# A change to a kernel

A Trainium2 kernel in raw Bass. Each change is traced through the code before it is run; then its result is given, and at the end why.

## The inputs

From the reference program:

~~~python
kernel_name = 'mk_prb_d1_jaxref_r4_5e4d83'
~~~

The reference program's inputs, by name, type and shape:

~~~text
L0_attn_x: float32 [2, 1024, 512]
L0_attn_Wq: float32 [512, 512]
L0_attn_Wk: float32 [512, 512]
L0_attn_Wv: float32 [512, 512]
L0_attn_Wg: float32 [512, 512]
L0_attn_Wo: float32 [512, 512]
L0_attn_gamma: float32 [512]
L0_attn_beta: float32 [512]
L0_ffn_up_kernel: float32 [512, 2048]
L0_ffn_up_bias: float32 [2048]
L0_ffn_down_kernel: float32 [2048, 512]
L0_ffn_down_bias: float32 [512]
~~~

## The kernel

This version passes the check below.

~~~python
from contextlib import ExitStack
import numpy as np
import concourse.bass as bass
from concourse import mybir
from concourse.alu_op_type import AluOpType as ALU
F32 = mybir.dt.float32
F16 = mybir.dt.float16
BF16 = mybir.dt.bfloat16
I32 = mybir.dt.int32
U16 = mybir.dt.uint16
U8 = mybir.dt.uint8
ACT = mybir.ActivationFunctionType
AX = mybir.AxisListType
P = 128
B, L, D, H = 2, 1024, 512, 16
HD = D // H
F = 4 * D
DT, FT = D // P, F // P
HPT = P // HD
C = 32
TB = 256
TG = B * TB
G = L // TB
NT = TG // P
NCH, CB = TG // C, TB // C
EPS = 1e-5
WS = 1024.0
LEAST = 2.0 ** -28
QB = 32
QW = 1024
EXPONENT = 0x7F800000
LEAST_EXPONENT = float(int(np.float32(1e-30).view(np.int32)) & EXPONENT)
PARTS = {"Ad": 2, "Al": 4, "U": 2, "Y": 4}
LARGE = [("W", j) for j in range(NT)] + [("up", 0)]
for _f in range(1, FT):
    LARGE += [("up", _f), ("dn", _f - 1)]
LARGE += [("dn", FT - 1)]
AFTER = [("C0", 0, 0)] + [(kind, dt, p) for kind, dts in (
    ("Ad", (0, 1)), ("C1", (0,)), ("Al", (0, 1)), ("C2", (0,)), ("U", (0, 1)), ("Ad", (2, 3)), ("X0", (0,)),
    ("Al", (2, 3)), ("U", (2, 3)), ("S", (0,)), ("X1", (0,)), ("Y", (0, 1, 2, 3))) for dt in dts for p in range(PARTS.get(kind, 1))]
def schedule():
    items, rest = [], list(AFTER)
    for n, large in enumerate(LARGE):
        items.append((*large, 0))
        if n < START:
            continue
        left = len(LARGE) - n
        todo = sum(kind in PARTS for kind, _, _ in rest)
        outputs = bool(rest) and all(kind == "Y" for kind, _, _ in rest)
        if outputs and n < OUTPUTS_FROM:
            continue
        count = -(-todo // left) if outputs else 2
        while rest and count and not (rest[0][0] == "Y" and not outputs):
            item = rest.pop(0)
            items.append(item)
            count -= item[0] in PARTS
    return items + rest
START = 3
OUTPUTS_FROM = START + 22
MAIN = schedule()
OF_FFN = ("W", "up", "dn")
BANK_TURN = [(kind, dt) for kind, dt, part in MAIN if kind in PARTS and part == 0]
QUANTISE_AT = {(kind, i): 1 for kind, i in (
    ("C0", 0), ("C1", 0), ("Al", 1), ("Al", 2), ("U", 3), ("S", 0), ("Y", 0), ("Y", 1))}
BEFORE_PROJECTIONS = 2
WO_AFTER = 1
FIRST = 0
DVE_STEPS = 67
def whole(kind, part):
    return part == PARTS.get(kind, 1) - 1
def first(g):
    return isinstance(g, int) and g == FIRST
class Tally:
    def __init__(self, sem):
        self.sem, self.base, self.n = sem, 0, 0
    def at(self, base):
        self.base, self.n = base, 0
    def mark(self, instruction):
        self.n += 1
        instruction.then_inc(self.sem, 1)
        return self.now()
    def now(self):
        return self.base + self.n
class Steps:
    def __init__(self):
        self.next = 0
    def run(self, step, n):
        for _ in range(n):
            step(self.next)
            self.next += 1
def layer_kernel(nc, x, Wq, Wk, Wv, Wg, Wo, gamma, beta, w_up, b_up, w_dn, b_dn, ident, masks, out):
    with ExitStack() as ctx:
        def sb(name, shape, dt):
            return ctx.enter_context(nc.sbuf_tensor(name, shape, dt))
        def sem(name):
            return ctx.enter_context(nc.semaphore(name))
        wT = sb("wT", [P, 4, 2, DT, D], F16)
        woT = sb("woT", [P, 2, DT, D], F16)
        wup = sb("wup", [P, DT, F], BF16)
        wdn = sb("wdn", [P, FT, D], BF16)
        bup = sb("bup", [P, FT], F32)
        gam = sb("gam", [P, DT], F32)
        bet = sb("bet", [P, DT], F32)
        row = sb("row", [P, D], F32)
        idf = sb("idf", [P, P], F32)
        idh = sb("idh", [P, P], F16)
        msk = sb("msk", [P, 64], U8)
        half = sb("half", [P, NT], F32)
        eps = sb("eps", [P, NT], F32)
        nat = sb("nat", [P, NT, D], F32)
        hl = sb("hl", [P, NT, 2, D], F16)
        st = sb("st", [P, NT, 6], F32)
        mv = sb("mv", [P, NT, 2], F32)
        ve = sb("ve", [P, NT], F32)
        rstd = sb("rstd", [P, NT], F32)
        xr = sb("xr", [P, 2, D], F32)
        xnT = sb("xnT", [P, 2, DT, TG], F16)
        xpT = sb("xpT", [P, 2, DT, TG], F16)
        ynT = sb("ynT", [P, 2, DT, TG], F16)
        q = sb("q", [P, DT, TG], F32)
        k = sb("k", [P, DT, TG], F32)
        pre = sb("pre", [P, DT, TG], F32)
        V = sb("V", [P, DT, TG], F32)
        A = sb("A", [P, DT, NCH, C], F32)
        S = sb("S", [P, DT, B, CB + 1, HD], F32)
        Stmp = sb("Stmp", [P, DT, B, HD], F32)
        suf = sb("suf", [P, 2 * TG], F32)
        Qd = sb("Qd", [P, 2, TG], F32)
        Kd = sb("Kd", [P, 2, TG], F32)
        Q8 = sb("Q8", [P, 2, TG // 2], F32)
        Q16 = sb("Q16", [P, 2, TG // 2], F32)
        K8_16 = sb("K8_16", [P, DT, TG], F32)
        K8, K16, y = K8_16[:, 0:2, :], K8_16[:, 2:4, :], K8_16
        KT = sb("KT", [P, 2, TG], F32)
        hid = sb("hid", [P, 2, TG], F32)
        hh = sb("hh", [P, 2, 2, TG], F16)
        qst = ynT[:, 0, :, :].rearrange("p a b -> p (a b)").bitcast(F32)
        qy = hid[:].rearrange("p a b -> p (a b)")
        qm = hh[:].rearrange("p f h b -> p f (h b)").bitcast(BF16)
        qsign = xr[:].bitcast(BF16)
        qabs = ynT[:, 1, 0:2, :].rearrange("p a b -> p (a b)").bitcast(BF16)
        qsmall = ynT[:, 1, 2:4, :].rearrange("p a b -> p (a b)").bitcast(BF16)
        qblk = sb("qblk", [P, 4, QW // QB], F32)
        idb = sb("idb", [P, P], BF16)
        acc = [ctx.enter_context(nc.psum_tensor(f"acc{j}", [P, D], F32)) for j in range(4)]
        two = [ctx.enter_context(nc.psum_tensor(f"two{j}", [P, D], F32)) for j in range(2)]
        gla = [ctx.enter_context(nc.psum_tensor(f"gla{j}", [P, D], F32)) for j in range(2)]
        proj_bank = [two[0], two[1], gla[0], gla[1]]
        back = acc[3][:].bitcast(BF16)
        x_in = sem("x_in")
        w_in = [sem(f"w_in{m}") for m in range(5)]
        c_in = sem("c_in")
        q_in = sem("q_in")
        res_in = [sem(f"res_in{j}") for j in range(NT)]
        out_done = [sem(f"out_done{j}") for j in range(NT)]
        xp_copied = sem("xp_copied")
        dve_step = sem("dve_step")
        w_T = sem("w_T")
        w_hi = sem("w_hi")
        w_full = sem("w_full")
        w_lo = sem("w_lo")
        wo_copy = sem("wo_copy")
        row_mm = sem("row_mm")
        row_ok = sem("row_ok")
        c_ready = sem("c_ready")
        p_ready = sem("p_ready")
        q_T = sem("q_T")
        q_y = sem("q_y")
        q_abs = sem("q_abs")
        q_sign = sem("q_sign")
        q_m = sem("q_m")
        q_code = sem("q_code")
        q_TT = sem("q_TT")
        q_ready = sem("q_ready")
        ln_stat = sem("ln_stat")
        ln_ve = sem("ln_ve")
        ln_rstd = sem("ln_rstd")
        ln_norm = sem("ln_norm")
        ln_hi = sem("ln_hi")
        ln_lo = sem("ln_lo")
        hl_T = sem("hl_T")
        hl_out = sem("hl_out")
        y_T = sem("y_T")
        proj = sem("proj")
        proj_out = sem("proj_out")
        v_out = sem("v_out")
        carry = sem("carry")
        qk_d = sem("qk_d")
        qk_l = sem("qk_l")
        qk_c = sem("qk_c")
        k_T = sem("k_T")
        a_d = sem("a_d")
        a_l = sem("a_l")
        a_d_out = sem("a_d_out")
        a_l_out = sem("a_l_out")
        u_mm = sem("u_mm")
        u_out = sem("u_out")
        s_ok = sem("s_ok")
        y_mm = sem("y_mm")
        y_out = sem("y_out")
        up_mm = sem("up_mm")
        h_f = sem("h_f")
        h_hi = sem("h_hi")
        h_lo = sem("h_lo")
        dn_mm = sem("dn_mm")
        acc_ok = sem("acc_ok")
        res_ok = sem("res_ok")
        comb = sem("comb")
        x_g = x.rearrange("b (g j p) d -> p b g j d", g=G, p=P)
        out_g = out.rearrange("b (g j p) d -> p b g j d", g=G, p=P)
        up_v = w_up.rearrange("(t p) (s n) -> t s p n", p=P, n=QW)
        dn_v = w_dn.rearrange("(s u p) n -> s p u n", p=P, u=QW // D)
        SLICES = [("up", t, s) for t in range(DT) for s in range(F // QW)] + [("dn", 0, s) for s in range(FT * D // QW)]
        def tile_of(dram, g, j):
            return dram[:, j // (NT // B), bass.ds(g, 1), j % (NT // B), :].rearrange("p a d -> p (a d)")
        def ln_index(kind, g):
            if kind == "y":
                return 2 * g + 2
            return 2 * g - 1
        def transposed_index(n):
            return n - 1 if isinstance(n, int) and n == 2 * G else n
        def full(n):
            return K8_16[:, n % 4, :]
        def res(j):
            return xr[:, j, :] if j < 2 else Kd[:, j - 2, :]
        def bank_of(kind, dt):
            return gla[BANK_TURN.index((kind, dt)) % 2]
        def wait_apart(engine, *waits):
            waits = [(s, n if isinstance(n, int) else engine.to_reg(n)) for s, n in waits]
            engine.wait_ge(c_in, 96)
            for s, n in waits:
                engine.wait_ge(s, n)
        block = ctx.enter_context(nc.Block())
        @block.sync
        def _(sp):
            def load_x(g):
                for b in range(B):
                    sp.dma_start(nat[:, b * 2:b * 2 + 2, :],
                                 x_g[:, b, bass.ds(g, 1), :, :].rearrange("p a j d -> p (a j) d")).then_inc(x_in, 16)
            stages = [pre, k, q, V, A]
            load_x(0)
            sp.dma_start(idf[:], ident).then_inc(c_in, 16)
            sp.dma_start(Q8[:, 0, 0:64], masks).then_inc(c_in, 16)
            sp.dma_start(gam[:], gamma.rearrange("(t p) -> p t", p=P), allow_slow_non_contiguous=True).then_inc(c_in, 16)
            sp.dma_start(bet[:], beta.rearrange("(t p) -> p t", p=P), allow_slow_non_contiguous=True).then_inc(c_in, 16)
            sp.dma_start(bup[:], b_up.rearrange("(t p) -> p t", p=P), allow_slow_non_contiguous=True).then_inc(c_in, 16)
            sp.dma_start(row[:], b_dn.rearrange("(a d) -> a d", a=1).to_broadcast([P, D])).then_inc(c_in, 16)
            def load_slice(n):
                kind, t, s = SLICES[n]
                src = up_v[t, s] if kind == "up" else dn_v[s]
                dst = qst if kind == "up" else qst.rearrange("p (u n) -> p u n", n=D)
                sp.dma_start(dst, src).then_inc(q_in, 16)
            load_slice(0)
            for m, w in enumerate((Wg, Wk, Wq, Wv, Wo)):
                dst = stages[m][:] if m < 4 else A[:].rearrange("p a b c -> p a (b c)")
                sp.dma_start(dst, w.rearrange("(t p) n -> p t n", p=P)).then_inc(w_in[m], 16)
                if m:
                    sp.wait_ge(q_T, m)
                    load_slice(m)
            sp.wait_ge(ln_lo, 4)
            load_x(1)
            for n in range(5, len(SLICES)):
                sp.wait_ge(q_T, n)
                load_slice(n)
                if n == 6:
                    sp.wait_ge(hl_out, 4)
                    sp.dma_start(xpT[:], xnT[:]).then_inc(xp_copied, 16)
            sp.wait_ge(q_ready, len(SLICES))
            def load_residual(g, j):
                sp.dma_start(res(j), tile_of(x_g, g, j)).then_inc(res_in[j], 16)
            def outputs(g, more):
                for j in range(NT):
                    sp.wait_ge(comb, 4 * (g - 1) + j + 1)
                    sp.dma_start(tile_of(out_g, g - 1, j), res(j)).then_inc(out_done[j], 16)
                for j in range(2 if more else NT):
                    sp.wait_ge(out_done[j], 16 * g)
                    if more:
                        load_residual(g, j)
            for j in range(2):
                load_residual(0, j)
            with sp.Fori(1, G) as g:
                sp.wait_ge(ln_lo, 4 * (2 * g + 1))
                load_x((g + 1) % G)
                sp.wait_ge(up_mm, 16 * g)
                sp.dma_start(xpT[:], xnT[:]).then_inc(xp_copied, 16)
                outputs(g, True)
            outputs(G, False)
        @block.gpsimd
        def _(pool):
            nc.gpsimd.memset(eps[:], EPS).then_inc(p_ready, 1)
            nc.gpsimd.memset(half[:], -0.5).then_inc(p_ready, 1)
            def low_halves(n):
                for j in range(NT):
                    pool.wait_ge(ln_hi, 4 * n + j + 1)
                    nc.gpsimd.tensor_tensor(hl[:, j, 1, :], nat[:, j, :], hl[:, j, 0, :], ALU.subtract).then_inc(ln_lo, 1)
            def layer_norm(n, low=True):
                pool.wait_ge(ln_stat, 4 * n + 4)
                nc.gpsimd.tensor_tensor(ve[:], mv[:, :, 1], eps[:], ALU.add).then_inc(ln_ve, 1)
                pool.wait_ge(ln_ve, n + 1)
                nc.gpsimd.tensor_tensor(rstd[:], ve[:], half[:], ALU.pow).then_inc(ln_rstd, 1)
                if low:
                    low_halves(n)
            def residual(g, j):
                pool.wait_ge(res_in[j], 16 * g)
                nc.gpsimd.tensor_tensor(res(j), res(j), row[:], ALU.add).then_inc(res_ok, 1)
            def main(g, ffn, rec):
                if ffn:
                    layer_norm(ln_index("y", g - 1))
                    for j in range(2):
                        residual(g, j)
                for kind, i, part in MAIN:
                    if kind == "up" and ffn:
                        n = FT * (g - 1) + i
                        pool.wait_ge(h_hi, n + 1)
                        if i >= 2:
                            pool.wait_ge(dn_mm, (FT - 1) * (g - 1) + i - 1)
                        nc.gpsimd.tensor_tensor(hh[:, i % 2, 1, :], hid[:, i % 2, :], hh[:, i % 2, 0, :],
                                                ALU.subtract).then_inc(h_lo, 1)
                    if (kind, i) == ("up", 11) and ffn:
                        for j in range(2, NT):
                            residual(g, j)
                    if kind == "X0" and rec:
                        layer_norm(ln_index("x", g + 1), low=False)
                    if kind == "X1" and rec:
                        low_halves(ln_index("x", g + 1))
            pool.wait_ge(p_ready, 2)
            layer_norm(0)
            for n in range(5 * DT):
                m, t = divmod(n, DT)
                hi, lo = (woT[:, 0, t, :], woT[:, 1, t, :]) if m == 4 else (wT[:, m, 0, t, :], wT[:, m, 1, t, :])
                pool.wait_ge(w_full, n + 1)
                pool.wait_ge(w_hi, n + 1)
                nc.gpsimd.tensor_tensor(lo, full(n), hi, ALU.subtract).then_inc(w_lo, 1)
            pool.wait_ge(row_ok, 1)
            main(FIRST, False, True)
            with pool.Fori(1, G) as g:
                main(g, True, True)
            main(G, True, False)
        @block.scalar
        def _(act):
            def transposed(n, dst, j, bank):
                act.wait_ge(hl_T, 4 * transposed_index(n) + j + 1)
                src = bank[:].bitcast(F16).rearrange("p (h t c) -> p h t c", h=2, t=DT)
                nc.scalar.activation(dst[:, :, :, j * P:(j + 1) * P], src, ACT.Copy).then_inc(hl_out, 1)
            def quantise(i):
                if i < len(SLICES):
                    cut = qy.bitcast(BF16).rearrange("p (n two) -> p n two", two=2)[:, :, 1]
                    act.wait_ge(q_y, i + 1)
                    if i:
                        act.wait_ge(q_m, i)
                    nc.scalar.activation(qabs, cut, ACT.Abs).then_inc(q_abs, 1)
                    if i >= 2:
                        act.wait_ge(q_code, i - 1)
                    nc.scalar.activation(qsign[:, i % 2, :], cut, ACT.Sign).then_inc(q_sign, 1)
                if i >= 2:
                    kind, t, s = SLICES[i - 2]
                    dst = (wup[:, t, s * QW:(s + 1) * QW] if kind == "up" else
                           wdn[:, s * (QW // D):(s + 1) * (QW // D), :].rearrange("p a b -> p (a b)"))
                    act.wait_ge(q_TT, i - 1)
                    nc.scalar.activation(dst, back, ACT.Copy).then_inc(q_ready, 1)
            def prepare(m):
                for t in range(DT):
                    n = DT * m + t
                    act.wait_ge(w_T, n + 1)
                    bank = proj_bank[n % 4]
                    if m == 4:
                        if t >= 2:
                            act.wait_ge(row_mm, t - 1)
                        nc.scalar.activation(Kd[:, :, :].rearrange("p a b -> p (a b)")[:, (t % 2) * D:(t % 2 + 1) * D],
                                             bank[:], ACT.Copy).then_inc(wo_copy, 1)
                    hi = woT[:, 0, t, :] if m == 4 else wT[:, m, 0, t, :]
                    func, scale = (ACT.Identity, gam[:, t:t + 1]) if m == 4 else (ACT.Copy, WS)
                    if n >= 4:
                        act.wait_ge(w_lo, n - 3)
                    nc.scalar.activation(full(n), bank[:], func, scale=scale).then_inc(w_full, 1)
                    nc.scalar.activation(hi, bank[:], func, scale=scale).then_inc(w_hi, 1)
            def main(g, ffn, rec):
                if rec:
                    if not first(g):
                        act.wait_ge(xp_copied, 16 * g)
                    for j in range(NT):
                        transposed(0 if first(g) else ln_index("x", g), xnT, j, two[j % 2])
                    if first(g):
                        steps.run(quantise, BEFORE_PROJECTIONS)
                    for dt in range(DT):
                        if dt == DT - 1 and ffn:
                            for j in range(NT):
                                transposed(ln_index("y", g - 1), ynT, j, acc[j])
                        n = 16 * g + 4 * dt
                        act.wait_ge(proj, n + 1)
                        nc.scalar.activation(pre[:, dt, :], proj_bank[0][:], ACT.Sigmoid, scale=1.0 / WS).then_inc(proj_out, 1)
                        act.wait_ge(proj, n + 2)
                        nc.scalar.activation(k[:, dt, :], proj_bank[1][:], ACT.Copy, scale=1.0 / WS).then_inc(proj_out, 1)
                        act.wait_ge(proj, n + 3)
                        nc.scalar.activation(q[:, dt, :], proj_bank[2][:], ACT.Copy,
                                             scale=HD ** -0.5 / WS / WS).then_inc(proj_out, 1)
                        if first(g):
                            if dt == WO_AFTER:
                                prepare(4)
                            steps.run(quantise, 1)
                if not rec:
                    for j in range(NT):
                        transposed(ln_index("y", g - 1), ynT, j, acc[j])
                for kind, i, part in MAIN:
                    if kind == "up" and ffn:
                        n = FT * (g - 1) + i
                        act.wait_ge(up_mm, n + 1)
                        if i >= 2:
                            act.wait_ge(h_lo, n - 1)
                        nc.scalar.activation(hid[:, i % 2, :], two[i % 2][:], ACT.Gelu_apprx_tanh,
                                             bias=bup[:, i:i + 1]).then_inc(h_f, 1)
                        act.wait_ge(h_f, n + 1)
                        if i >= 2:
                            act.wait_ge(dn_mm, (FT - 1) * (g - 1) + i - 1)
                        nc.scalar.activation(hh[:, i % 2, 0, :], hid[:, i % 2, :], ACT.Copy).then_inc(h_hi, 1)
                    if (kind, i) == ("up", 9) and ffn:
                        if rec:
                            act.wait_ge(a_d, 4 * g + 4)
                        for j in range(2, NT):
                            act.dma_start(res(j), tile_of(x_g, g - 1, j)).then_inc(res_in[j], 16)
                    if kind == "U" and whole(kind, part) and rec:
                        act.wait_ge(u_mm, 4 * g + i + 1)
                        if ffn and i == 0:
                            act.wait_ge(carry, g)
                        nc.scalar.activation(S[:, i, :, 1:, :],
                                             bank_of("U", i)[:].rearrange("p (b c v) -> p b c v", b=B, c=CB),
                                             ACT.Copy).then_inc(u_out, 1)
                    if kind == "Y" and whole(kind, part) and rec:
                        act.wait_ge(y_mm, 4 * g + i + 1)
                        nc.scalar.activation(y[:, i, :], bank_of("Y", i)[:], ACT.Copy).then_inc(y_out, 1)
                    if first(g) and whole(kind, part):
                        steps.run(quantise, QUANTISE_AT.get((kind, i), 0))
            steps = Steps()
            act.wait_ge(c_ready, 1)
            for m in range(4):
                steps.run(quantise, 1)
                prepare(m)
            main(FIRST, False, True)
            with act.Fori(1, G) as g:
                main(g, True, True)
            main(G, True, False)
        @block.vector
        def _(dve):
            chain = Tally(dve_step)
            def link(instruction):
                chain.mark(instruction)
                dve.wait_ge(dve_step, chain.now())
            def statistics(n, src, ready, count):
                for j in range(NT):
                    dve.wait_ge(ready, count(j))
                    chain.mark(nc.vector.bn_stats(st[:, j, :], src(j)))
                    wait_apart(dve, (dve_step, chain.now()))
                    nc.vector.bn_aggr(mv[:, j, :], st[:, j, :]).then_inc(ln_stat, 1)
            def normalise(n, src):
                dve.wait_ge(ln_rstd, n + 1)
                for j in range(NT):
                    nc.vector.tensor_scalar(nat[:, j, :], src(j), mv[:, j, 0:1], rstd[:, j:j + 1],
                                            ALU.subtract, ALU.mult).then_inc(ln_norm, 1)
                for j in range(NT):
                    dve.wait_ge(ln_norm, 4 * n + j + 1)
                    nc.vector.tensor_copy(hl[:, j, 0, :], nat[:, j, :]).then_inc(ln_hi, 1)
            def v_transposed(g, dt):
                dve.wait_ge(proj, 16 * g + 4 * dt + 4)
                nc.vector.transpose(V[:, dt, :], proj_bank[3][:]).then_inc(v_out, 1)
            def of(t, hf):
                return t[:, 2 * hf:2 * hf + 2, :].rearrange("p a b -> p (a b)")
            def blocks(ap, c):
                return ap.rearrange("p (n c) -> p n c", c=c)
            def double(hf, c):
                p, s = blocks(of(pre, hf), 2 * c), blocks(suf[:], 2 * c)
                n = 2 * TG // (2 * c)
                link(nc.vector.tensor_tensor(s[:, :, 0:c], s[:, :, 0:c],
                                             p[:, :, 2 * c - 1:2 * c].to_broadcast([P, n, c]), ALU.mult))
                link(nc.vector.tensor_tensor(p[:, :, c:2 * c], p[:, :, c:2 * c],
                                             p[:, :, c - 1:c].to_broadcast([P, n, c]), ALU.mult))
            def decays(g, hf):
                dve.wait_ge(proj_out, 12 * g + 6 * hf + 6)
                a = of(pre, hf)
                link(nc.vector.tensor_scalar(a, a, LEAST, None, ALU.max))
                pairs, s2 = blocks(a, 2), blocks(suf[:], 2)
                chain.mark(nc.vector.memset(s2[:, :, 1:2], 1.0))
                link(nc.vector.tensor_copy(s2[:, :, 0:1], pairs[:, :, 1:2]))
                link(nc.vector.tensor_tensor(pairs[:, :, 1:2], pairs[:, :, 1:2], pairs[:, :, 0:1], ALU.mult))
                double(hf, 2)
            def in_block(g, hf):
                if hf:
                    dve.wait_ge(a_d, 4 * g + 2)
                p, s = blocks(of(pre, hf), 8), blocks(suf[:], 8)
                qv, kv = blocks(of(q, hf), 8), blocks(of(k, hf), 8)
                qd, kd = (blocks(t[:].rearrange("p a b -> p (a b)"), 8) for t in (Qd, Kd))
                chain.mark(nc.vector.reciprocal(qd[:, :, 0:4], s[:, :, 0:4]))
                chain.mark(nc.vector.reciprocal(kd[:, :, 4:8], p[:, :, 4:8]))
                chain.mark(nc.vector.tensor_tensor(qd[:, :, 4:8], qv[:, :, 4:8], p[:, :, 4:8], ALU.mult))
                link(nc.vector.tensor_tensor(kd[:, :, 0:4], kv[:, :, 0:4], s[:, :, 0:4], ALU.mult))
                chain.mark(nc.vector.tensor_tensor(qd[:, :, 0:4], qd[:, :, 0:4], qv[:, :, 0:4], ALU.mult))
                nc.vector.tensor_tensor(kd[:, :, 4:8], kd[:, :, 4:8], kv[:, :, 4:8], ALU.mult).then_inc(qk_d, 1)
            def level(g, hf, c, Ql, Kl):
                if hf and c == 8:
                    dve.wait_ge(a_l, 4 * g + 2)
                n = 2 * TG // (2 * c)
                p, s = blocks(of(pre, hf), 2 * c), blocks(suf[:], 2 * c)
                qv, kv = blocks(of(q, hf), 2 * c), blocks(of(k, hf), 2 * c)
                ql = Ql[:].rearrange("p a (n c) -> p (a n) c", c=c)
                kl = blocks(Kl.rearrange("p a b -> p (a b)"), 2 * c)
                chain.mark(nc.vector.tensor_tensor(ql, qv[:, :, c:2 * c], p[:, :, c:2 * c], ALU.mult))
                nc.vector.tensor_tensor(kl[:, :, 0:c], kv[:, :, 0:c], s[:, :, 0:c], ALU.mult).then_inc(qk_l, 1)
            def whole_chunk(g, hf):
                chain.mark(nc.vector.tensor_tensor(of(q, hf), of(q, hf), of(pre, hf), ALU.mult))
                nc.vector.tensor_tensor(of(k, hf), of(k, hf), suf[:], ALU.mult).then_inc(qk_c, 1)
                dve.wait_ge(qk_c, 2 * g + hf + 1)
                if hf:
                    dve.wait_ge(u_mm, 4 * g + 2)
                nc.vector.transpose(KT[:].rearrange("p a b -> p (a b)"), of(k, hf)).then_inc(k_T, 1)
            def rest_of_chain(g, hf):
                double(hf, 4)
                level(g, hf, 8, Q8, K8)
                double(hf, 8)
                level(g, hf, 16, Q16, K16)
                double(hf, 16)
                whole_chunk(g, hf)
            def spread(m, lo, dims):
                return m[:, None, lo:lo + dims]
            def weights_out_in_block(g, dt):
                wait_apart(dve, (a_d, 4 * g + dt + 1))
                nc.vector.copy_predicated(A[:, dt, :, :], msk[:, 0:32].unsqueeze(1).to_broadcast([P, NCH, C]),
                                          bank_of("Ad", dt)[:].rearrange("p (c t) -> p c t", t=C)).then_inc(a_d_out, 1)
            def weights_out_levels(g, dt):
                wait_apart(dve, (a_l, 4 * g + dt + 1), (a_d_out, 4 * g + dt + 1))
                src = bank_of("Al", dt)
                to = A[:, dt, :, :].rearrange("p c (h u e) -> p c h u e", h=2, u=2)[:, :, :, 1, :]
                chain.mark(nc.vector.copy_predicated(
                    to, msk[:, 32:48].rearrange("p (h e) -> p h e", h=2).unsqueeze(1).to_broadcast([P, NCH, 2, 8]),
                    src[:, 0:TG // 2].rearrange("p (c h e) -> p c h e", h=2, e=8)))
                wait_apart(dve, (dve_step, chain.now()))
                nc.vector.copy_predicated(A[:, dt, :, 16:32], msk[:, 48:64].unsqueeze(1).to_broadcast([P, NCH, 16]),
                                          src[:, TG // 2:TG].rearrange("p (c t) -> p c t", t=16)).then_inc(a_l_out, 1)
            def states(g):
                dve.wait_ge(u_out, 4 * g + 4)
                dec = pre[:].rearrange("p a (b c t) -> p a b c t", b=B, c=CB)
                for c in range(CB):
                    d = dec[:, :, :, c, C - 1:C].to_broadcast([P, DT, B, HD])
                    link(nc.vector.tensor_tensor(Stmp[:], S[:, :, :, c, :], d, ALU.mult))
                    add = nc.vector.tensor_tensor(S[:, :, :, c + 1, :], S[:, :, :, c + 1, :], Stmp[:], ALU.add)
                    if c < CB - 1:
                        link(add)
                    else:
                        add.then_inc(s_ok, 1)
            def combine(g, j):
                dve.wait_ge(acc_ok, 4 * (g - 1) + j + 1)
                dve.wait_ge(res_ok, 4 * (g - 1) + j + 1)
                nc.vector.scalar_tensor_tensor(res(j), acc[j][:], 1.0 / WS, res(j),
                                               ALU.mult, ALU.add).then_inc(comb, 1)
            def quantise(i):
                nb = QW // QB
                def blk(ap):
                    return ap.rearrange("p (n b) -> p n b", b=QB)
                if i < len(SLICES):
                    kind, t, s = SLICES[i]
                    amax, inv, scl = qblk[:, 0, :], qblk[:, 1, :], qblk[:, 2 + i % 2, :]
                    e, up = amax.bitcast(I32), 0 if kind == "up" else 10
                    dve.wait_ge(q_T, i + 1)
                    for h in range(2):
                        r = slice(h * nb // 2, (h + 1) * nb // 2)
                        chain.mark(nc.vector.tensor_reduce(amax[:, r], blk(acc[h][:]), AX.X, ALU.max,
                                                           apply_absolute_value=True))
                    dve.wait_ge(dve_step, chain.now())
                    link(nc.vector.tensor_scalar(e, e, EXPONENT, None, ALU.bitwise_and))
                    link(nc.vector.tensor_scalar(scl.bitcast(I32), e, LEAST_EXPONENT, float((up - 3) << 23), ALU.max, ALU.add))
                    link(nc.vector.tensor_scalar(inv.bitcast(I32), scl.bitcast(I32), -1.0, float((254 + up) << 23), ALU.mult, ALU.add))
                    if i:
                        dve.wait_ge(q_sign, i)
                    for h in range(2):
                        r = slice(h * nb // 2, (h + 1) * nb // 2)
                        y = nc.vector.tensor_tensor(blk(qy[:, h * D:(h + 1) * D]), blk(acc[h][:]),
                                                    inv[:, r].unsqueeze(2).to_broadcast([P, nb // 2, QB]), ALU.mult)
                        if h:
                            y.then_inc(q_y, 1)
                if 1 <= i <= len(SLICES):
                    n = i - 1
                    m = qm[:, n % 2, :]
                    bits = m.bitcast(U16)
                    scl = qblk[:, 2 + n % 2, :].bitcast(BF16).rearrange("p (n two) -> p n two", two=2)[:, :, 1:2]
                    dve.wait_ge(q_abs, n + 1)
                    if n >= 2:
                        dve.wait_ge(q_TT, n - 1)
                    clamped = chain.mark(nc.vector.tensor_scalar(m, qabs, 2.0, 12.0, ALU.max, ALU.min))
                    one = chain.mark(nc.vector.tensor_scalar(qsmall, qabs, 0.5, None, ALU.is_ge))
                    dve.wait_ge(dve_step, clamped)
                    added = chain.mark(nc.vector.tensor_scalar(bits, bits, 32.0, None, ALU.add))
                    dve.wait_ge(dve_step, one)
                    two_less = chain.mark(nc.vector.tensor_scalar(qabs, qabs, 1.5, -2.0, ALU.is_ge, ALU.add))
                    dve.wait_ge(dve_step, added)
                    chain.mark(nc.vector.tensor_scalar(bits, bits, 0xFFC0, None, ALU.bitwise_and))
                    dve.wait_ge(dve_step, two_less)
                    nc.vector.tensor_tensor(qsmall, qsmall, qabs, ALU.add).then_inc(q_m, 1)
                    dve.wait_ge(q_m, n + 1)
                    link(nc.vector.tensor_tensor(m, m, qsmall, ALU.add))
                    link(nc.vector.tensor_tensor(blk(m), blk(m), scl.to_broadcast([P, nb, QB]), ALU.mult))
                    dve.wait_ge(q_sign, n + 1)
                    nc.vector.tensor_tensor(m, m, qsign[:, n % 2, :], ALU.mult).then_inc(q_code, 1)
            def main(g, ffn, rec):
                if rec:
                    if first(g):
                        steps.run(quantise, BEFORE_PROJECTIONS)
                    v_transposed(g, 0)
                    if ffn:
                        nc.vector.tensor_copy(S[:, :, :, 0, :], S[:, :, :, CB, :]).then_inc(carry, 1)
                if ffn:
                    n = ln_index("y", g - 1)
                    statistics(n, lambda j: acc[j][:], y_T, lambda j: 4 * (g - 1) + j + 1)
                    dve.wait_ge(hl_T, 4 * transposed_index(n))
                    normalise(n, lambda j: acc[j][:])
                if rec:
                    more = 1 if first(g) else 0
                    steps.run(quantise, more)
                    v_transposed(g, 1)
                    steps.run(quantise, more)
                    decays(g, 0)
                    v_transposed(g, 2)
                    steps.run(quantise, more)
                    if first(g):
                        dve.wait_ge(row_mm, DT)
                        nc.vector.tensor_tensor(row[:], row[:], acc[2][:], ALU.add).then_inc(row_ok, 1)
                        dve.wait_ge(w_T, 5 * DT)
                        link(nc.vector.memset(A[:], 0.0))
                    in_block(g, 0)
                    v_transposed(g, 3)
                    steps.run(quantise, more)
                    if first(g):
                        dve.wait_ge(w_lo, 5 * DT)
                    rest_of_chain(g, 0)
                for kind, i, part in MAIN:
                    if rec and whole(kind, part):
                        if kind == "C0":
                            decays(g, 1)
                        if kind == "C1":
                            in_block(g, 1)
                        if kind == "C2":
                            rest_of_chain(g, 1)
                        if kind == "Ad":
                            weights_out_in_block(g, i)
                        if kind == "Al":
                            weights_out_levels(g, i)
                        if kind == "X0":
                            n = ln_index("x", g + 1)
                            statistics(n, lambda j: nat[:, j, :], x_in, lambda j: 32 * (g + 2))
                            dve.wait_ge(hl_T, 4 * transposed_index(n))
                            normalise(n, lambda j: nat[:, j, :])
                        if kind == "S":
                            states(g)
                    if (kind, i) == ("dn", FT - 1) and ffn:
                        for j in range(NT):
                            combine(g, j)
                        if rec:
                            for j in range(2, NT):
                                dve.wait_ge(out_done[j], 16 * g)
                    if first(g) and whole(kind, part):
                        steps.run(quantise, QUANTISE_AT.get((kind, i), 0))
            steps = Steps()
            dve.wait_ge(c_in, 96)
            chain.mark(nc.vector.tensor_copy(idb[:], idf[:]))
            chain.mark(nc.vector.tensor_copy(idh[:], idf[:]))
            chain.mark(nc.vector.tensor_copy(msk[:], Q8[:, 0, 0:64]))
            chain.mark(nc.vector.memset(S[:, :, :, 0, :], 0.0))
            link(nc.vector.tensor_copy(Qd[:].rearrange("p a b -> p (a b)")[:, 0:DT * P].rearrange("p (t c) -> p t c", c=P),
                                       bet[:].unsqueeze(2).to_broadcast([P, DT, P])))
            nc.vector.tensor_scalar(gam[:], gam[:], WS, None, ALU.mult).then_inc(c_ready, 1)
            statistics(0, lambda j: nat[:, j, :], x_in, lambda j: 32)
            normalise(0, lambda j: nat[:, j, :])
            dve.wait_ge(c_ready, 1)
            for m in range(4):
                steps.run(quantise, 1)
            main(FIRST, False, True)
            before = chain.now()
            with dve.Fori(1, G) as g:
                chain.at(before + (g - 1) * DVE_STEPS)
                main(g, True, True)
                assert chain.n == DVE_STEPS, chain.n
            chain.at(before + (G - 1) * DVE_STEPS)
            main(G, True, False)
        @block.tensor
        def _(pe):
            def halves_T(n, j, bank):
                pe.wait_ge(ln_lo, 4 * n + j + 1)
                bank = bank[:].bitcast(F16).rearrange("p (h t c) -> p h t c", h=2, t=DT)
                for h in range(2):
                    for t in range(DT):
                        last = nc.tensor.transpose(bank[:, h, t, :], hl[:, j, h, t * P:(t + 1) * P], idh[:])
                last.then_inc(hl_T, 1)
            def project(g, dt):
                for m in range(4):
                    if dt and m < 3:
                        pe.wait_ge(proj_out, 12 * g + 3 * (dt - 1) + m + 1)
                    if dt and m == 3:
                        pe.wait_ge(v_out, 4 * g + dt)
                    for t in range(DT):
                        w = wT[:, m, :, t, dt * P:(dt + 1) * P]
                        for a, b in ((0, 0), (0, 1), (1, 0)):
                            last = nc.tensor.matmul(proj_bank[m][:], w[:, a, :], xnT[:, b, t, :],
                                                    start=(t == 0 and (a, b) == (0, 0)), stop=(t == DT - 1 and a == 1))
                    last.then_inc(proj, 1)
            def up(g, f):
                n = FT * (g - 1) + f
                if f == 0:
                    pe.wait_ge(xp_copied, 16 * g)
                if f >= 2:
                    pe.wait_ge(h_f, n - 1)
                for t in range(DT):
                    for b in range(2):
                        last = nc.tensor.matmul(two[f % 2][:], wup[:, t, f * P:(f + 1) * P], xpT[:, b, t, :],
                                                start=(t == 0 and b == 0), stop=(t == DT - 1 and b == 1))
                last.then_inc(up_mm, 1)
            def down(g, f):
                pe.wait_ge(h_lo, FT * (g - 1) + f + 1)
                for j in range(NT):
                    for b in range(2):
                        last = nc.tensor.matmul(acc[j][:], hh[:, f % 2, b, j * P:(j + 1) * P], wdn[:, f, :],
                                                start=False, stop=(f == FT - 1 and b == 1))
                    if f == FT - 1:
                        last.then_inc(acc_ok, 1)
                if f < FT - 1:
                    last.then_inc(dn_mm, 1)
            def output_projection(g, j):
                for t in range(DT):
                    for a, b in ((0, 0), (0, 1), (1, 0)):
                        nc.tensor.matmul(acc[j][:], ynT[:, a, t, j * P:(j + 1) * P], woT[:, b, t, :],
                                         start=(t == 0 and (a, b) == (0, 0)), stop=False)
            def turn(g, kind, dt):
                n = BANK_TURN.index((kind, dt))
                if n < 2:
                    return []
                k2, d2 = BANK_TURN[n - 2]
                return [({"Ad": a_d_out, "Al": a_l_out, "U": u_out, "Y": y_out}[k2], 4 * g + d2 + 1)]
            def tiles(dst, lhsT, rhs, start=True, stop=True):
                for i in range(HPT):
                    r = slice(HD * i, HD * (i + 1))
                    last = nc.tensor.matmul(dst[r], lhsT[r], rhs[r], start=start, stop=stop)
                return last
            def chunks_of(kind, part):
                n = NCH // PARTS[kind]
                return range(n * part, n * (part + 1))
            def weights_in_block(g, dt, part):
                if part == 0:
                    wait_apart(pe, *turn(g, "Ad", dt), (qk_d, 2 * g + dt // 2 + 1))
                for c in chunks_of("Ad", part):
                    r = slice(C * c, C * (c + 1))
                    last = tiles(bank_of("Ad", dt)[:, r], Kd[:, dt % 2, r], Qd[:, dt % 2, r])
                if whole("Ad", part):
                    last.then_inc(a_d, 1)
            def weights_levels(g, dt, part):
                l, bank = dt % 2, bank_of("Al", dt)
                if part == 0:
                    wait_apart(pe, *turn(g, "Al", dt), (qk_l, 4 * g + 2 * (dt // 2) + 2))
                for c in chunks_of("Al", part):
                    r, h = slice(C * c, C * (c + 1)), slice(16 * c, 16 * (c + 1))
                    tiles(bank[:, h], K8[:, l, r], Q8[:, l, h])
                    last = tiles(bank[:, TG // 2 + 16 * c:TG // 2 + 16 * (c + 1)], K16[:, l, r], Q16[:, l, h])
                if whole("Al", part):
                    last.then_inc(a_l, 1)
            def chunk_states(g, dt, part):
                if part == 0:
                    wait_apart(pe, *turn(g, "U", dt), (k_T, 2 * g + dt // 2 + 1), (v_out, 4 * g + dt + 1))
                for c in chunks_of("U", part):
                    r = slice(C * c, C * (c + 1))
                    last = tiles(bank_of("U", dt)[:, r], KT[:, dt % 2, r], V[:, dt, r])
                if whole("U", part):
                    last.then_inc(u_mm, 1)
            def outputs(g, dt, part):
                if part == 0:
                    wait_apart(pe, *turn(g, "Y", dt), (a_l_out, 4 * g + dt + 1), (s_ok, g + 1))
                for c in chunks_of("Y", part):
                    r = slice(C * c, C * (c + 1))
                    tiles(bank_of("Y", dt)[:, r], V[:, dt, r], A[:, dt, c, :], True, False)
                    last = tiles(bank_of("Y", dt)[:, r], S[:, dt, c // CB, c % CB, :], q[:, dt, r], False, True)
                if whole("Y", part):
                    last.then_inc(y_mm, 1)
            def quantise(i):
                if i < len(SLICES):
                    pe.wait_ge(q_in, 16 * (i + 1))
                    if i:
                        pe.wait_ge(q_y, i)
                    for b in range(QW // P):
                        last = nc.tensor.transpose(acc[b // 4][:, (b % 4) * P:(b % 4 + 1) * P],
                                                   qst[:, b * P:(b + 1) * P], idf[:])
                    last.then_inc(q_T, 1)
                if i >= 2:
                    pe.wait_ge(q_code, i - 1)
                    if i >= 3:
                        pe.wait_ge(q_ready, i - 2)
                    for b in range(QW // P):
                        last = nc.tensor.transpose(back[:, b * P:(b + 1) * P], qm[:, i % 2, b * P:(b + 1) * P], idb[:])
                    last.then_inc(q_TT, 1)
            def prepare(m):
                pe.wait_ge(w_in[m], 16)
                stage = (pre, k, q, V, A)[m]
                for t in range(DT):
                    n = DT * m + t
                    if n >= 4:
                        pe.wait_ge(w_hi, n - 3)
                    bank = proj_bank[n % 4]
                    for o in range(DT):
                        src = stage[:, o, t * P:(t + 1) * P] if m < 4 else stage[:, o, :, :].rearrange("p a b -> p (a b)")[:, t * P:(t + 1) * P]
                        last = nc.tensor.transpose(bank[:, o * P:(o + 1) * P], src, idf[:])
                    last.then_inc(w_T, 1)
                    if m == 4:
                        pe.wait_ge(wo_copy, t + 1)
                        mm = nc.tensor.matmul(acc[2][:], Qd[:].rearrange("p a b -> p (a b)")[:, t * P:(t + 1) * P],
                                              Kd[:].rearrange("p a b -> p (a b)")[:, (t % 2) * D:(t % 2 + 1) * D],
                                              start=(t == 0), stop=(t == DT - 1))
                        mm.then_inc(row_mm, 1)
            def y_transposed(g):
                pe.wait_ge(y_out, 4 * g)
                for j in range(NT):
                    for t in range(DT):
                        last = nc.tensor.transpose(acc[j][:, t * P:(t + 1) * P], y[:, t, j * P:(j + 1) * P], idf[:])
                    last.then_inc(y_T, 1)
            def main(g, ffn, rec):
                if rec:
                    n = 0 if first(g) else ln_index("x", g)
                    for j in range(NT):
                        if j >= 2:
                            pe.wait_ge(hl_out, 4 * n + j - 1)
                        halves_T(n, j, two[j % 2])
                    if first(g):
                        steps.run(quantise, BEFORE_PROJECTIONS)
                        pe.wait_ge(w_lo, 4 * DT)
                    pe.wait_ge(hl_out, 4 * n + 4)
                    project(g, 0)
                    if first(g):
                        steps.run(quantise, 1)
                if ffn:
                    if rec:
                        pe.wait_ge(v_out, 4 * g + 1)
                    else:
                        pe.wait_ge(comb, 4 * (g - 1))
                    y_transposed(g)
                if rec:
                    for dt in range(1, DT):
                        if dt == DT - 1 and ffn:
                            for j in range(NT):
                                halves_T(ln_index("y", g - 1), j, acc[j])
                        project(g, dt)
                        if first(g) and dt == WO_AFTER:
                            pe.wait_ge(proj_out, 3 * dt + 3)
                            pe.wait_ge(v_out, dt + 1)
                            prepare(4)
                            pe.wait_ge(w_hi, 5 * DT)
                        if first(g):
                            steps.run(quantise, 1)
                    pe.wait_ge(proj_out, 12 * g + 12)
                    pe.wait_ge(v_out, 4 * g + 4)
                else:
                    for f in range(2):
                        up(g, f)
                    for j in range(NT):
                        halves_T(ln_index("y", g - 1), j, acc[j])
                if ffn:
                    pe.wait_ge(hl_out, 4 * transposed_index(ln_index("y", g - 1)) + 4)
                    pe.wait_ge(w_lo, 5 * DT)
                    pe.wait_ge(q_ready, len(SLICES))
                for kind, i, part in MAIN:
                    if ffn and kind == "W":
                        output_projection(g, i)
                    if ffn and kind == "up" and (rec or i >= 2):
                        up(g, i)
                    if ffn and kind == "dn":
                        down(g, i)
                    if rec and kind == "Ad":
                        weights_in_block(g, i, part)
                    if rec and kind == "Al":
                        weights_levels(g, i, part)
                    if rec and kind == "U":
                        chunk_states(g, i, part)
                    if rec and kind == "Y":
                        outputs(g, i, part)
                    if first(g) and whole(kind, part):
                        steps.run(quantise, QUANTISE_AT.get((kind, i), 0))
            steps = Steps()
            pe.wait_ge(c_in, 96)
            for m in range(4):
                steps.run(quantise, 1)
                prepare(m)
            pe.wait_ge(w_hi, 4 * DT)
            main(FIRST, False, True)
            with pe.Fori(1, G) as g:
                main(g, True, True)
            main(G, True, False)
_INS = ["L0_attn_x", "L0_attn_Wq", "L0_attn_Wk", "L0_attn_Wv", "L0_attn_Wg", "L0_attn_Wo", "L0_attn_gamma",
        "L0_attn_beta", "L0_ffn_up_kernel", "L0_ffn_up_bias", "L0_ffn_down_kernel", "L0_ffn_down_bias"]
def constants():
    s = np.arange(P)[:, None] % C
    t, u = np.arange(C)[None, :], np.arange(16)[None, :]
    in_block = (s // 8 == t // 8) & (s <= t)
    t8 = 16 * (u // 8) + 8 + u % 8
    level8 = (s // 16 == t8 // 16) & (s % 16 < 8)
    level16 = (s < 16) & (u >= 0)
    return np.eye(P, dtype=np.float32), np.concatenate([in_block, level8, level16], axis=1).astype(np.float32)
def kernel(**inputs):
    import numpy as _np
    import concourse.bacc as _bacc
    from concourse import mybir as _mybir
    from concourse.bass_utils import run_bass_kernel_spmd as _run
    nc = _bacc.Bacc("TRN2", target_bir_lowering=False, num_devices=1)
    arrays, args = {}, []
    ident, masks = constants()
    named = [(name, _np.ascontiguousarray(inputs[name])) for name in _INS] + [("ident", ident), ("masks", masks)]
    for name, a in named:
        arrays[f"in_{name}_dram"] = a
        args.append(nc.dram_tensor(f"in_{name}_dram", a.shape, _mybir.dt.from_np(a.dtype), kind="ExternalInput").ap())
    out = nc.dram_tensor("out_0_dram", (B, L, D), _mybir.dt.float32, kind="ExternalOutput").ap()
    layer_kernel(nc, *args, out)
    r = _run(nc, [arrays], core_ids=[0])
    return r.results[0]["out_0_dram"]
~~~

## The check

Each version is built for the chip and then run in the instruction-level simulator with its race detector on. The run must end, and the outputs must be finite and agree with the reference within bounds. A version can fail by a data race, a semaphore race, a deadlock, NaN or inf, wrong values, a read of memory that it has not written, or a refusal by the build. The simulator fills memory that was never written with NaN and refuses most reads of bytes that still belong to an earlier tile.

## Change 1, to the kernel above

~~~diff
--- before.py
+++ after.py
@@ -60,8 +60,7 @@
 MAIN = schedule()
 OF_FFN = ("W", "up", "dn")
 BANK_TURN = [(kind, dt) for kind, dt, part in MAIN if kind in PARTS and part == 0]
-QUANTISE_AT = {(kind, i): 1 for kind, i in (
-    ("C0", 0), ("C1", 0), ("Al", 1), ("Al", 2), ("U", 3), ("S", 0), ("Y", 0), ("Y", 1))}
+QUANTISE_AT = {("C0", 0): 2, ("C1", 0): 1, ("C2", 0): 2, ("S", 0): 1, ("Y", 0): 1, ("Y", 1): 1}
 BEFORE_PROJECTIONS = 2
 WO_AFTER = 1
 FIRST = 0
@@ -395,9 +394,9 @@
                         nc.scalar.activation(q[:, dt, :], proj_bank[2][:], ACT.Copy,
                                              scale=HD ** -0.5 / WS / WS).then_inc(proj_out, 1)
                         if first(g):
+                            steps.run(quantise, 1)
                             if dt == WO_AFTER:
                                 prepare(4)
-                            steps.run(quantise, 1)
                 if not rec:
                     for j in range(NT):
                         transposed(ln_index("y", g - 1), ynT, j, acc[j])
@@ -616,14 +615,15 @@
                     v_transposed(g, 1)
                     steps.run(quantise, more)
                     decays(g, 0)
+                    if first(g):
+                        dve.wait_ge(row_mm, DT)
+                        nc.vector.tensor_tensor(row[:], row[:], acc[2][:], ALU.add).then_inc(row_ok, 1)
+                    in_block(g, 0)
                     v_transposed(g, 2)
                     steps.run(quantise, more)
                     if first(g):
-                        dve.wait_ge(row_mm, DT)
-                        nc.vector.tensor_tensor(row[:], row[:], acc[2][:], ALU.add).then_inc(row_ok, 1)
                         dve.wait_ge(w_T, 5 * DT)
                         link(nc.vector.memset(A[:], 0.0))
-                    in_block(g, 0)
                     v_transposed(g, 3)
                     steps.run(quantise, more)
                     if first(g):
@@ -840,13 +840,13 @@
                             for j in range(NT):
                                 halves_T(ln_index("y", g - 1), j, acc[j])
                         project(g, dt)
+                        if first(g):
+                            steps.run(quantise, 1)
                         if first(g) and dt == WO_AFTER:
                             pe.wait_ge(proj_out, 3 * dt + 3)
                             pe.wait_ge(v_out, dt + 1)
                             prepare(4)
                             pe.wait_ge(w_hi, 5 * DT)
-                        if first(g):
-                            steps.run(quantise, 1)
                     pe.wait_ge(proj_out, 12 * g + 12)
                     pe.wait_ge(v_out, 4 * g + 4)
                 else:
~~~

### Trace

1. Hunks in order.
 - `QUANTISE_AT`: now C0 twice, C1 once, C2 twice, S, Y0 and Y1 once. It drives `steps.run(quantise, …)` on tensor, vector and scalar, so acc[0], acc[1], `back` (acc[3]), `q_y`, `q_T`, `q_code`, `q_TT`.
 - Scalar: at dt 1 the quantise step now precedes `prepare(4)`.
 - Vector: the `row` add and `in_block(g, 0)` move before `v_transposed(g, 2)`. The `memset(A)` stays behind `w_T` 20. Buffers: Qd, Kd, row, acc[2].
 - Tensor: at dt 1 quantise now precedes `prepare(4)`.

2. Step counts. SLICES holds 8 up and 8 dn, 16 in all, so indices 0 to 17 are needed. Before MAIN each engine runs 4 + 2 + 4 = 10 (0 to 9). MAIN now adds 2+1+2+1+1+1 = 8, total 18. C0 takes 10 and 11, C1 takes 12, C2 takes 13 and 14, S 15, Y0 16, Y1 17. The totals agree on all three engines.

3. Do the dt 1 moves block? Tensor runs project 1, step 7, then `prepare(4)`. Step 7 needs `q_y` 7 and `q_code` 6, both posted by the end of vector step 6, which precedes `v_transposed(g, 1)`. Vector step 7 follows that transpose, which needs `proj` 8, posted by project 1 before tensor step 7. Scalar step 7 needs `q_y` 8 and `q_TT` 6; tensor step 7 posts the latter. Vector then runs `decays(g, 0)` with `proj_out` 6, which scalar posted before its step 7. `row_mm` 4 follows from `prepare(4)` on tensor and scalar, neither of which needs a later vector item here. No cycle.

4. Can the earlier `in_block(g, 0)` overwrite Qd or Kd while `prepare(4)` uses them? Its matmuls read Qd (beta) and Kd (the copy of Wo). `dve.wait_ge(row_mm, DT)` demands all four, each with its increment on the matmul itself, and the PSUM page of the Trainium skill says engine-attached updates fire on completion. Scalar's writes of Kd precede those matmuls through `wo_copy`. The inputs pre, q, k for dt 0 and 1 are covered by `proj_out` 6 in `decays`. A is not touched by `in_block`. In the loop the move only passes a transpose of V, a disjoint buffer. Those accesses are ordered.

5. MAIN at C0 on g = 0. Tensor step 10 needs `q_y` 10, from vector step 9. Tensor step 11 needs `q_y` 11, from vector step 10, which vector reaches after `decays(g, 1)`. That waits for `proj_out` 12, already obtainable because tensor itself waited for it before MAIN. Vector step 10 gets `q_T` 11 from tensor step 10. C0 passes.

6. C1: vector runs `in_block(g, 1)`, which waits for `a_d` 2. Tensor's Ad0 and Ad1 come before C1 in AFTER, so that is met. Tensor step 12 needs `q_y` 12, from vector step 11 at C0. Fine.

7. C2 is the new place. AFTER gives Al0, Al1, C2, U0, U1, and `schedule()` pops in that order. Tensor does nothing else for C2, so it goes straight to steps 13 and 14. Step 13 needs `q_y` 13 and `q_code` 12, both satisfied after vector step 12 at C1. Step 14 executes `pe.wait_ge(q_y, i)`, that is 14, and the fourteenth increment belongs to vector step 13.

8. When does vector reach step 13? At C2 it first runs `rest_of_chain(g, 1)`. `level` waits for `a_l` 2, from Al0 and Al1, already issued. `whole_chunk(g, 1)` then has `if hf: dve.wait_ge(u_mm, 4 * g + 2)`, that is `u_mm` 2. The second increment comes from `chunk_states` for U1 on tensor, and both U0 and U1 lie behind step 14 on that queue.

9. Is there another source? `q_y` is raised only in vector's `quantise`, once per slice, and holds 13 after steps 0 to 12. `u_mm` is raised only at the end of U and holds 0. Step 14 is below 16, so its first branch with the wait is live. Tensor's matmuls and waits are in program order on its queue, and U0 cannot be issued past the wait. With a single step at C2 the chain would close, but the second closes a loop: tensor waits for vector, vector for tensor.

10. Later places (S, Y0, Y1) are never reached. The moves of hunks 2 to 4 gave no earlier fault. The cycle at C2 of the first group holds on every schedule, since no timing alters either wait, so the forecast is a hang there.

Verdict before the run: it deadlocks (chance of passing: 2 in 100).

### Result

The version deadlocked.

~~~text
DeadlockException: Deadlock detected!
simulate(): machine quiescent with 33 timeline(s) still parked — deadlock:
  core 0 I-100: parked on SemWait { wait: SyncWait { sync_type: semaphore, id: 127, ant_name: Some("q_T"), wait_mode: sem_ge_imm, wait_value: Some(15), wait_reg: None }, receive_overhead_ns: 0 }
  core 0 I-1733: parked on SemWait { wait: SyncWait { sync_type: semaphore, id: 156, ant_name: Some("u_mm"), wait_mode: sem_ge_imm, wait_value: Some(2), wait_reg: None }, receive_overhead_ns: 7 }
  core 0 I-275: parked on SemWait { wait: SyncWait { sync_type: semaphore, id: 135, ant_name: Some("ln_stat"), wait_mode: sem_ge_imm, wait_value: Some(8), wait_reg: None }, receive_overhead_ns: 35 }
[cut]
~~~

## Trying a fix

Steps 7 to 9 found this: `u_mm` 2 is vector's wait in `whole_chunk(g, 1)`, and `q_T` 15 is the increment that tensor step 14 never posts. The second C2 step must follow U1; placing it there keeps every other new position.

~~~diff
--- before.py
+++ after.py
@@ -61,5 +61,5 @@
 OF_FFN = ("W", "up", "dn")
 BANK_TURN = [(kind, dt) for kind, dt, part in MAIN if kind in PARTS and part == 0]
-QUANTISE_AT = {("C0", 0): 2, ("C1", 0): 1, ("C2", 0): 2, ("S", 0): 1, ("Y", 0): 1, ("Y", 1): 1}
+QUANTISE_AT = {("C0", 0): 2, ("C1", 0): 1, ("C2", 0): 1, ("U", 1): 1, ("S", 0): 1, ("Y", 0): 1, ("Y", 1): 1}
 BEFORE_PROJECTIONS = 2
 WO_AFTER = 1
~~~

Tensor step 13 needs only `q_y` 13 and earlier handshakes, so U0 and U1 can issue and post `u_mm` 2. Vector step 13 then posts `q_y` 14 for tensor step 14. The steps still total 8 in MAIN and 18 overall. A hidden race in the moved `in_block(g, 0)` or at S is the remaining risk; `row_mm` and `proj_out` cover its buffers, so it weighs little. Chance of passing: 93 in 100.

The patched version passed the check.

The pass confirms that one step at C2 and one after U1 run to the end with the other moves of the change in place; no run tested those moves alone, and the patched version was not run on a chip. The patch cures the fault: tensor issues U0 and U1 before step 14, with no wait added. It gives up only the doubled step at C2. The doubled C0 needs no mending.

## Why change 1 failed

The rule comes from the code: a wait must not precede, on its own queue, work that the awaited increment needs. Before the change `QUANTISE_AT` had no step at C2. The only quantise step between C1 and U0 was step 12, after Al1. Tensor waited there for `q_y` 12, which vector step 11 posts at C1, ahead of vector's wait for `u_mm` 2, so tensor could go on to U0 and U1. A chip would hang too; the Trainium skill's page on debugging hangs lists unsatisfiable semaphore waits as a cause.

The trace in hindsight. The forecast was right, and steps 7 to 9 decided it. Recounted, the steps before MAIN are 4 + 2 + 4 = 10, MAIN adds 8, and C2 takes 13 and 14.

The result settles steps 3, 5 and 6: the moved `prepare(4)` and the doubled C0 did not block, since vector reached the `u_mm` wait. The patched version's pass agrees with the remark in step 9 that a single step at C2 would close. It also keeps the move of `in_block` that step 4 cleared, and that of the `row` add, whose wait step 3 traced. No step rested on left-out lines.

To carry over. When interleaved steps are moved between slots shared by several in-order queues, find for each wait of a moved step the instruction that posts the awaited increment. Check that neither that instruction nor anything ahead of it on its queue needs, directly or through other queues, work that lies behind the wait. A slot with two steps needs this check for its second step too, since that step may wait for another queue's first step in the same slot.
